# A change to a kernel

A Trainium2 kernel in Tile. Each change is traced through the code before it is run; then its result is given, and at the end why.

## The kernel

This version passes the check below. Parts that the changes do not touch are left out, as marked.

~~~python
from contextlib import ExitStack, nullcontext
import concourse.bass as bass
import concourse.tile as tile
from concourse import mybir
from concourse.masks import make_identity
from concourse._compat import with_exitstack
FP = mybir.dt.float32
U8 = mybir.dt.uint8
AF = mybir.ActivationFunctionType
ALU = mybir.AluOpType
AX = mybir.AxisListType
P = 128
C = 64
D = 512
DH = 1024
HEADS = 8
G = 4
T = G * P
KD = D // P
Q = 256
EPS = 1e-5
BIG = 3.4028234663852886e38
LA = LD = LG = 0.33
B11, B21, B22, T1, T2, T3, T4 = range(7)
ORDER = (B11, T1, T2, B21, T3, B22, T4)
RING = 20
@with_exitstack
def kernel_body(
    ctx: ExitStack,
    tc: tile.TileContext,
    x: bass.AP,
    adj: bass.AP,
    adjT: bass.AP,
    mask_j: bass.AP,
    mask_i: bass.AP,
    mask_grp: bass.AP,
    mask_col: bass.AP,
# ... lines 38 to 55 left out
):
    nc = tc.nc
    NT = x.shape[0]
    NPAIR = NT // P
    NGRP = NPAIR // G
    SCALE = 64 ** -0.5
    const = ctx.enter_context(tc.tile_pool(name="const", bufs=1))
    wring = ctx.enter_context(tc.tile_pool(name="wring", bufs=RING))
    xp = ctx.enter_context(tc.tile_pool(name="xp", bufs=3))
    big = ctx.enter_context(tc.tile_pool(name="big", bufs=8))
    sp = ctx.enter_context(tc.tile_pool(name="sp", bufs=3))
    work = ctx.enter_context(tc.tile_pool(name="work", bufs=7))
    grp = ctx.enter_context(tc.tile_pool(name="grp", bufs=2))
    small = ctx.enter_context(tc.tile_pool(name="small", bufs=4))
    dram = ctx.enter_context(tc.tile_pool(name="dram", bufs=1, space=bass.MemoryType.DRAM))
    ps_acc = ctx.enter_context(tc.tile_pool(name="ps_acc", bufs=4, space=bass.MemoryType.PSUM))
    ps_gt = ctx.enter_context(tc.tile_pool(name="ps_gt", bufs=4, space=bass.MemoryType.PSUM))
    ident = const.tile([P, P], FP, name="ident")
    make_identity(nc, ident)
    identc = const.tile([P, C], FP, name="identc")
    nc.vector.tensor_add(identc, ident[:, 0:C], ident[:, C:P])
    bones = const.tile([P, 2, C], FP, name="bones")
    nc.vector.memset(bones, 0.0)
    nc.vector.memset(bones[0:C, 0, :], 1.0)
    nc.vector.memset(bones[C:P, 1, :], 1.0)
    ones = const.tile([P, P], FP, name="ones")
    nc.vector.memset(ones, 1.0)
    eps_t = const.tile([P, 1], FP, name="eps_t")
    nc.vector.memset(eps_t, EPS)
    def in_turn(*engines):
        stack = ExitStack()
        for e in engines:
            stack.enter_context(tc.issue_after(
                next(i for i in reversed(nc.cur_bb.bb.instructions) if i.engine == e)
            ))
        return stack
    PE, DVE, ACT, POOL, SP = (
        getattr(mybir.EngineType, n) for n in ("PE", "DVE", "Activation", "Pool", "SP")
    )
    def load_group(q):
        g0 = q * 2 * G
        xg = xp.tile([P, G, D], FP, name=f"x_{q}", tag="x")
        xsrc = x[q * T : (q + 1) * T, :].rearrange("(p t) d -> t p d", t=P)
        if q == 0:
            nc.scalar.dma_start(out=xg[:, 0:2], in_=xsrc[:, 0:2])
        atc = grp.tile([P, G, C], FP, name=f"atc_{q}", tag="atc", bufs=3)
        nc.sync.dma_start(out=atc, in_=adjT[g0 : g0 + 2 * G].rearrange("(p g) e i -> (g e) p i", g=2))
        if q == 0:
            nc.sync.dma_start(out=xg[:, 2:4], in_=xsrc[:, 2:4])
        adn = grp.tile([P, G, C], FP, name=f"adn_{q}", tag="adn", bufs=2)
        nc.sync.dma_start(out=adn, in_=adj[g0 : g0 + 2 * G].rearrange("(p g) i e -> (g i) p e", g=2))
        g = dict(q=q, atc=atc, adn=adn, x=xg)
        if q > 0:
            wb = grp.tile([P, G, C], FP, name=f"wb_{q}", tag="wb", bufs=1)
            for h in range(2):
                nc.sync.dma_start(
                    out=wb[h * C : (h + 1) * C],
                    in_=adj[g0 : g0 + 2 * G, 0, :].rearrange("(p g) e -> g p e", g=2)[h].partition_broadcast(C),
                )
            nc.sync.dma_start(out=xg, in_=xsrc)
            g["wb"] = wb
            load_atx(g)
            load_masks(g)
        return g
    def load_atx(g):
        g0 = g["q"] * 2 * G
        atx = grp.tile([P, 2, C], FP, name=f"atx_{g['q']}", tag="atx", bufs=3)
        for h in range(2):
            nc.sync.dma_start(
                out=atx[h * C : (h + 1) * C],
                in_=adjT[g0 : g0 + 2 * G].rearrange("(a z) e i -> z e a i", z=4)[1 + h],
            )
        g["atx"] = atx
    def load_masks(g):
        q = g["q"]
        mj = grp.tile([P, 2, 2, C], U8, name=f"mj_{q}", tag="mj", bufs=3)
        for p in range(2):
            nc.sync.dma_start(
                out=mj[p * C : (p + 1) * C].rearrange("p a g j -> p (a g j)"),
                in_=mask_j[p, q * 2 * P : (q + 1) * 2 * P].partition_broadcast(C),
            )
        mr = grp.tile([P, G, C], U8, name=f"mr_{q}", tag="mr", bufs=3)
        for h in range(2):
            nc.sync.dma_start(
                out=mr[h * C : (h + 1) * C].rearrange("p a i -> p (a i)"),
                in_=mask_grp[h, q * G * C : (q + 1) * G * C].partition_broadcast(C),
            )
        g["mj"], g["mr"] = mj, mr
    first = load_group(0)
    def load_row(src, n, name):
        t = const.tile([P, n], FP, name=name)
        nc.gpsimd.dma_start(out=t, in_=src.partition_broadcast(P))
        return t
    def load_col(src, n, name):
        t = const.tile([P, n], FP, name=name)
        nc.gpsimd.dma_start(out=t, in_=src.rearrange("(c p) -> p c", p=P))
        return t
    b1_bc = load_row(b1, DH, "b1_bc")
    ga_col = load_col(gamma, DH // P, "ga_col")
    be_col = load_col(beta, DH // P, "be_col")
    b2_bc = load_row(b2, D, "b2_bc")
    gb1_col = load_col(gb1, KD, "gb1_col")
    gb2_col = load_col(gb2, KD, "gb2_col")
    gb3_bc = load_row(gb3, D, "gb3_bc")
    bo_bc = load_row(bout, D, "bo_bc")
    wa_bc = const.tile([P, D], FP, name="wa_bc")
    bw_bc = const.tile([P, D], FP, name="bw_bc")
    mcol8 = const.tile([P, NPAIR], U8, name="mcol8")
    nc.gpsimd.dma_start(out=mcol8, in_=mask_col)
    mcol = const.tile([P, NPAIR], FP, name="mcol")
    nc.vector.tensor_copy(mcol, mcol8)
    mi8 = const.tile([P, NPAIR], U8, name="mi8")
    nc.gpsimd.dma_start(out=mi8, in_=mask_i)
    mi = const.tile([P, NPAIR], FP, name="mi")
    nc.vector.tensor_copy(mi, mi8)
    class Weight:
        def __init__(self, src, col0, name, halves=1, scaled=False):
            self.src, self.col0, self.name, self.halves, self.scaled = src, col0, name, halves, scaled
            self.kept = []
        def quad_src(self, u, k, n):
            r0, c0 = (u * 2 + k) * 2 * P, self.col0 + n * Q
            return self.src[r0 : r0 + 2 * P, c0 : c0 + Q].rearrange("(c p) n -> p c n", p=P)
        def tile(self, what, q, u):
            return wring.tile([P, 2, Q], FP, name=f"{self.name}{what}_{q}_{u}", tag="wq")
        def load(self, q, what, u):
            t = self.tile(f"w{what}", q, u)
            if what < 3 and not self.scaled:
                k, n = ((0, 0), (1, 0), (1, 1))[what]
                nc.sync.dma_start(out=t, in_=self.quad_src(u, k, n))
            else:
                nc.sync.dma_start(out=t, in_=self.kept[u][what])
            return t
        def load_quads(self):
            quads = []
            for u in range(self.halves):
                b = {}
                for k, n in ((0, 0), (0, 1), (1, 1), (1, 0)):
                    b[k, n] = self.tile(f"b{k}{n}", 0, u)
                    nc.sync.dma_start(out=b[k, n], in_=self.quad_src(u, k, n))
                quads.append(b)
            return quads
        def make(self, quads, engine):
            got = [[None] * self.halves for _ in range(7)]
            to_keep = []
            for u, b in enumerate(quads):
                t1, t2, t3, t4 = (self.tile(f"t{n}", 0, u) for n in range(1, 5))
# ... lines 202 to 208 left out
                for what, t in (whole | made if self.scaled else made).items():
                    kept[what] = dram.tile([P, 2, Q], FP, name=f"{self.name}k{what}_{u}", tag=f"{self.name}k{what}_{u}")
# ... lines 211 to 218 left out
        def load_raw(self):
            self.raw = []
            for u in range(self.halves):
                t = big.tile([P, 4, 2, Q], FP, name=f"{self.name}r_{u}", tag="big")
                for n, (k, m) in enumerate(((0, 0), (0, 1), (1, 1), (1, 0))):
                    nc.sync.dma_start(out=t[:, n], in_=self.quad_src(u, k, m))
                self.raw.append(t)
        def scale(self):
            quads = []
            for u, raw in enumerate(self.raw):
                s = big.tile([P, 4, 2, Q], FP, name=f"{self.name}s_{u}", tag="big")
                b = {}
                for n, (k, m) in enumerate(((0, 0), (0, 1), (1, 1), (1, 0))):
                    for c in range(2):
                        f = (u * 2 + k) * 2 + c
                        nc.scalar.mul(s[:, n, c], raw[:, n, c], ga_col[:, f : f + 1])
                    b[k, m] = s[:, n]
                quads.append(b)
            return quads
        def beta_times(self):
            bb = sp.tile([P, DH // P, P], FP, name="bb", tag="s")
            nc.gpsimd.tensor_copy(bb, be_col.unsqueeze(2).to_broadcast([P, DH // P, P]))
            ps = ps_gt.tile([P, 2, Q], FP, name="bwps", tag="gt")
            for n in range(2):
                for c in range(DH // P):
                    u, k, kc = c // 4, c // 2 % 2, c % 2
                    nc.tensor.matmul(
                        ps[:, n, :], bb[:, c, :], self.raw[u][:, ((0, 1), (3, 2))[k][n], kc, :],
                        start=(c == 0 and n == 0), stop=(c == DH // P - 1), skip_group_check=True,
                    )
            nc.scalar.copy(bw_bc, ps.rearrange("p n f -> p (n f)"))
    w_1 = [Weight(W1T, n * D, f"w1{'ab'[n]}") for n in range(2)]
    w_2 = Weight(W2T, 0, "w2", halves=2, scaled=True)
    w_g = [Weight(t, 0, f"gw{'abc'[n]}") for n, t in enumerate((gW1, gW2, gW3))]
    w_q, w_k, w_v = (Weight(Wqkv, n * D, f"w{'qkv'[n]}") for n in range(3))
    w_o = Weight(Wout, 0, "wo")
    w_l1 = Weight(w, 0, "w")
    class Stream:
        def __init__(self, uses):
            self.todo = []
            for wt, q in uses:
                if q == 0:
                    self.todo.append((wt, q, None, 8 * wt.halves))
                else:
                    self.todo += [(wt, q, what, wt.halves) for what in ORDER]
            self.here = {}
            self.held = 0
        def pump(self):
            while self.todo and self.held + self.todo[0][3] <= RING:
                wt, q, what, n = self.todo.pop(0)
                self.held += n
                if q > 0:
                    self.here[wt, q, what] = [wt.load(q, what, u) for u in range(wt.halves)]
                elif wt is w_1[0]:
                    quads = wt.load_quads()
                    with in_turn(DVE):
                        self.here[wt, q] = wt.make(quads, nc.vector)
                else:
                    self.here[wt, q] = wt.make(wt.scale() if wt.scaled else wt.load_quads(), nc.gpsimd)
        def take(self, wt, q, what):
            self.pump()
            if q > 0:
                return self.here.pop((wt, q, what))
            return self.here[wt, q][what]
        def done(self, wt, q, what):
            if q > 0:
                self.held -= wt.halves
            elif what == ORDER[-1]:
                self.held -= 8 * wt.halves
            self.pump()
    def load_wa():
        a_bc = work.tile([P, D], FP, name="a_bc", tag="w")
        nc.gpsimd.dma_start(out=a_bc, in_=a.partition_broadcast(P))
        wr = []
        for c in range(KD):
            t = work.tile([P, D], FP, name=f"wr_{c}", tag="w")
            nc.sync.dma_start(out=t, in_=w[c * P : (c + 1) * P, :])
            wr.append(t)
        return a_bc, wr
    def make_wa(a_bc, wr):
        wa_col = small.tile([P, KD], FP, name="wa_col", tag="wa_col", bufs=1)
        for c in range(KD):
            nc.vector.scalar_tensor_tensor(
                wr[c], wr[c], 1.0, a_bc, ALU.mult, ALU.mult, accum_out=wa_col[:, c : c + 1]
            )
        dg = work.tile([P, KD, P], FP, name="wa_diag", tag="w")
        for c in range(KD):
            nc.vector.tensor_scalar_mul(dg[:, c, :], ident, wa_col[:, c : c + 1])
        return dg
    def spread_wa(dg):
        ps = ps_gt.tile([P, D], FP, name="wa_ps", tag="gt")
        nc.tensor.matmul(ps, ones, dg.rearrange("p c d -> p (c d)"), start=True, stop=True)
        nc.scalar.copy(wa_bc, ps)
    def bcast(t, n):
        return t.unsqueeze(2).to_broadcast([P, n, C])
    def row2(t, c0):
        return t[:, c0 : c0 + Q].unsqueeze(1).to_broadcast([P, 2, Q])
    def rstd(mv, n, key):
        rs = small.tile([P, n], FP, name=f"rs_{key}", tag="rs")
        nc.scalar.activation(rs, mv[:, :, 1], AF.Sqrt, bias=eps_t)
        nc.vector.reciprocal(rs, rs)
        return rs
    def layer_norm(xg, key):
        mv = small.tile([P, G, 2], FP, name=f"mv_{key}", tag="mv")
        for p in range(G):
            st = small.tile([P, 6], FP, name=f"st_{key}_{p}", tag="st")
            nc.vector.bn_stats(st, xg[:, p, :])
            nc.vector.bn_aggr(mv[:, p, :], st)
        rs = rstd(mv, G, key)
        for p in range(G):
            nc.vector.tensor_scalar(
                xg[:, p, :], xg[:, p, :], mv[:, p, 0:1], rs[:, p : p + 1], ALU.subtract, ALU.mult
            )
    def graph_T(src, mat, dst, duo, key):
        ps = [ps_gt.tile([P, 4, 2, C], FP, name=f"gt_{key}_{duo}_{g}", tag="gt") for g in range(2)]
        for c in range(4):
            for p in range(2):
                for f in range(2):
                    for g in range(2):
                        rows, c0 = slice(g * C, (g + 1) * C), c * P + f * C
                        nc.tensor.matmul(
                            ps[g][f * C : (f + 1) * C, c, p, :],
                            src(2 * duo + p)[rows, c0 : c0 + C],
                            mat[rows, 2 * duo + p, :],
                            start=True, stop=True,
                        )
        o = dst[:, :, duo * Q : (duo + 1) * Q].rearrange("p c (a g i) -> p c a g i", a=2, g=2)
        for g in range(2):
            nc.scalar.copy(o[:, :, :, g, :], ps[g])
    last_add = {}
    def behind(key):
        return tc.issue_after(last_add[key]) if key in last_add else nullcontext()
    class Left:
        def __init__(self, key):
            self.key = key
            self.t = big.tile([P, KD, T], FP, name=f"aT_{key}", tag="big")
        def quad(self, m, k):
            return self.t[:, 2 * k : 2 * k + 2, m * Q : (m + 1) * Q]
        def sums(self):
            s = sp.tile([P, 3, 2, Q], FP, name=f"s_{self.key}", tag="s")
            s1, s2, s4 = (s[:, n] for n in range(3))
            s3 = self.quad(1, 0)
            nc.vector.tensor_add(s1, s3, self.quad(1, 1))
            nc.vector.tensor_sub(s2, s1, self.quad(0, 0))
            nc.vector.tensor_sub(s3, self.quad(0, 0), s3)
            nc.vector.tensor_sub(s4, self.quad(0, 1), s2)
            self.left = {
                B11: self.quad(0, 0), B21: self.quad(0, 1), B22: s4, T4: self.quad(1, 1),
                T1: s1, T2: s2, T3: s3,
            }
            return self
    def product(acc, lefts, wt_q, what, first, last, flipped):
        ws = stream.take(*wt_q, what)
        n_k = 2 * len(lefts)
# ... lines 373 to 385 left out
    def multiply(lefts, wt_q, dst, key, flipped=False, res=None, stops=(3,)):
        acc = [ps_acc.tile([P, 2, Q], FP, name=f"{n}_{key}", tag="acc") for n in "ab"]
        def snap(ps, m, n, what):
            t = work.tile([P, 2, Q], FP, name=f"{what}_{key}", tag="w")
            if res is None:
                nc.scalar.copy(t, ps)
            else:
                nc.vector.tensor_add(t, ps, res(m, n))
            return t
        pa, pc = acc
        product(pa, lefts, wt_q, B11, True, False, flipped)
        s1 = snap(pa, 0, 0, "u1")
        if 1 in stops:
            yield
        product(pc, lefts, wt_q, T1, True, False, flipped)
        s5 = snap(pc, 1, 1, "u5")
        product(pa, lefts, wt_q, T2, False, False, flipped)
        s2 = snap(pa, 0, 1, "u2")
        if 3 in stops:
            yield
        pb = ps_acc.tile([P, 2, Q], FP, name=f"c_{key}", tag="acc")
        product(pb, lefts, wt_q, B21, True, True, flipped)
        nc.vector.tensor_add(dst(0, 0), pb, s1)
        product(pa, lefts, wt_q, T3, False, False, flipped)
        nc.vector.tensor_add(dst(1, 1), pa, s5)
        if 5 in stops:
            yield
        product(pc, lefts, wt_q, B22, False, True, flipped)
        last_add[key] = nc.vector.tensor_add(dst(0, 1), pc, s2).ins
        product(pa, lefts, wt_q, T4, False, True, flipped)
        if res is None:
            nc.scalar.copy(dst(1, 0), pa)
        else:
            nc.vector.tensor_add(dst(1, 0), pa, res(1, 0))
    def whole(gen):
        for _ in gen:
            pass
    def nat(t):
        return lambda m, n: t[:, 2 * m : 2 * m + 2, n * Q : (n + 1) * Q]
    def turned(t):
        return lambda m, n: t[:, 2 * n : 2 * n + 2, m * Q : (m + 1) * Q]
    def prepare(g):
        q, atc, adn = g["q"], g["atc"], g["adn"]
        ht = grp.tile([P, G, C], FP, name=f"ht_{q}", tag="ht", bufs=1)
        nc.vector.tensor_scalar(ht, atc, 0.0, None, ALU.not_equal)
        db = small.tile([P, 2, G], FP, name=f"db_{q}", tag="db")
        nc.vector.reduce_sum(db[:, 1], ht, axis=AX.X)
        hn = grp.tile([P, 2, G, C], FP, name=f"hn_{q}", tag="hn", bufs=1)
        deg = small.tile([P, G], FP, name=f"deg_{q}", tag="deg")
        rowsum = small.tile([P, G], FP, name=f"rowsum_{q}", tag="rowsum")
        def by_rows():
            nc.vector.tensor_scalar(hn[:, 0], adn, 0.0, None, ALU.not_equal)
            nc.vector.reduce_sum(deg, hn[:, 0], axis=AX.X)
            nc.vector.reduce_sum(rowsum, adn, axis=AX.X)
        if q == 0:
            d_ps = [ps_gt.tile([P, G], FP, name=f"dps_{q}_{h}", tag="gt") for h in range(2)]
            for p in range(G):
                for h in range(2):
                    rows = slice(h * C, (h + 1) * C)
                    nc.tensor.matmul(
                        d_ps[h][rows, p : p + 1], ht[rows, p, :], atc[rows, p, 0:1], start=True, stop=True
                    )
            for h in range(2):
                rows = slice(h * C, (h + 1) * C)
                nc.vector.tensor_copy(db[rows, 0], d_ps[h][rows])
        else:
            by_rows()
            nc.vector.tensor_mul(hn[:, 1], hn[:, 0], g["wb"])
            nc.vector.reduce_sum(db[:, 0], hn[:, 1], axis=AX.X)
        gt0 = small.tile([P, 2, G], FP, name=f"gt0_{q}", tag="gt0")
        nc.vector.tensor_scalar(gt0, db, 0.0, None, ALU.is_gt)
        inv = small.tile([P, 2, G], FP, name=f"inv_{q}", tag="inv")
        nc.vector.tensor_mul(inv, db, gt0)
        nc.vector.tensor_sub(inv, inv, gt0)
        nc.vector.tensor_scalar_add(inv, inv, 1.0)
        nc.vector.reciprocal(inv, inv)
        nc.vector.tensor_mul(inv, inv, gt0)
        cs = small.tile([P, G], FP, name=f"cs_{q}", tag="cs")
        g["cs"], g["rowsum"] = cs, rowsum
        dg = grp.tile([P, G, C], FP, name=f"dg_{q}", tag="dg", bufs=1)
        nc.vector.tensor_mul(dg, identc.unsqueeze(1).to_broadcast([P, G, C]), bcast(inv[:, 0], G))
        hb = grp.tile([P, G, C], FP, name=f"hb_{q}", tag="hb", bufs=1)
        nc.vector.tensor_mul(hb, ht, bcast(inv[:, 1], G))
        yield
        rb_ps = ps_gt.tile([P, G, C], FP, name=f"rbps_{q}", tag="gt")
# ... lines 471 to 474 left out
        rb = grp.tile([P, G, C], FP, name=f"rb_{q}", tag="rb", bufs=1)
        nc.scalar.copy(rb, rb_ps)
        sm = grp.tile([P, G, C], FP, name=f"smat_{q}", tag="smat", bufs=2)
        s_ps = [ps_gt.tile([P, G, C], FP, name=f"sps_{q}_{h}", tag="gt") for h in range(2)]
# ... lines 479 to 491 left out
    def prepare_masks(g):
        q = g["q"]
        mj, mr = g["mj"], g["mr"]
        neg = grp.tile([P, 2, 2, C], FP, name=f"neg_{q}", tag="neg", bufs=1)
# ... lines 496 to 500 left out
        m2 = grp.tile([P, G, C], FP, name=f"m2_{q}", tag="m2", bufs=1)
        nc.vector.tensor_mul(m2, mr, bcast(mcol[:, q * G : (q + 1) * G], G))
        adt = grp.tile([P, G, C], FP, name=f"adt_{q}", tag="adt", bufs=1)
# ... lines 504 to 506 left out
        nc.vector.scalar_tensor_tensor(adt, g["atc"], LG / LA, adt, ALU.mult, ALU.add)
        nc.vector.tensor_mul(adt, adt, m2)
        g["neg"], g["adt"] = neg, adt
    def first_half(g):
        q, xg = g["q"], g["x"]
        pair = lambda p: xg[:, p, :]
        left = Left(f"l0_{q}")
        for duo in range(2):
            graph_T(pair, g["sm"], left.t, duo, f"l0_{q}")
        left.sums()
        yield "c1"
        h = [big.tile([P, 2, DH], FP, name=f"h_{q}_{m}", tag="big") for m in range(2)]
        for n in range(2):
            for i, _ in enumerate(multiply(
                [left], (w_1[n], q),
                lambda m, k: h[m][:, :, n * D + k * Q : n * D + (k + 1) * Q],
                f"l0w1{n}_{q}",
                res=lambda m, k: row2(b1_bc, n * D + k * Q),
                stops=(3, 5) if q == 1 and n == 0 else (3,),
            )):
                yield f"w1{'ab'[n]}{i + 1}"
            yield "w1" + "ab"[n]
            if n == 0:
                st = small.tile([P, G, 2, 6], FP, name=f"sth_{q}", tag="sth", bufs=2)
            with behind(f"l0w1{n}_{q}"):
                for m in range(2):
                    hn = h[m][:, :, n * D : (n + 1) * D]
                    nc.scalar.activation(hn, hn, AF.Relu)
                    for p in range(2):
                        nc.vector.bn_stats(st[:, 2 * m + p, n, :], hn[:, p, :])
            if n == 0:
                if q > 0:
                    with behind(f"l0w10_{q}"):
                        residual(g)
                yield "resid"
        for m in range(2):
            mv = small.tile([P, 2, 2], FP, name=f"mvh_{q}_{m}", tag="mvh")
            for p in range(2):
                nc.vector.bn_aggr(mv[:, p, :], st[:, 2 * m + p].rearrange("p c s -> p (c s)"))
            rs = rstd(mv, 2, f"h_{q}_{m}")
            for p in range(2):
                nc.vector.tensor_scalar(
                    h[m][:, p, :], h[m][:, p, :], mv[:, p, 0:1], rs[:, p : p + 1], ALU.subtract, ALU.mult
                )
        yield "lnh"
        lefts = [Left(f"l0h{u}_{q}") for u in range(2)]
        for duo in range(2):
            for u in range(2):
                graph_T(
                    lambda p: h[p // 2][:, p % 2, u * D : (u + 1) * D], g["sm"], lefts[u].t, duo, f"l0h{u}_{q}"
                )
            if duo == 0:
                yield "c2a"
        if q == 0:
            with in_turn(DVE):
                residual(g)
        for left in lefts:
            left.sums()
        yield "c2b"
        gen = multiply(lefts, (w_2, q), nat(xg), f"l0w2_{q}", res=nat(xg))
        next(gen)
        yield "w21"
        whole(gen)
        layer_norm(xg, f"l0_{q}")
        s4 = small.tile([P, G], FP, name=f"s4_{q}", tag="s4")
        for p in range(G):
            prod = work.tile([P, D], FP, name=f"xwa_{q}_{p}", tag="w")
            nc.vector.scalar_tensor_tensor(
                prod, xg[:, p, :], 1.0, wa_bc, ALU.mult, ALU.mult, accum_out=s4[:, p : p + 1]
            )
        e = grp.tile([P, G, C], FP, name=f"e_{q}", tag="e", bufs=1)
        nc.vector.tensor_mul(e, identc.unsqueeze(1).to_broadcast([P, G, C]), bcast(s4, G))
        yield "w2"
        ss = ps_gt.tile([P, G, C], FP, name=f"ss_{q}", tag="gt")
        nc.tensor.matmul(
            ss.rearrange("p a i -> p (a i)"), bones.rearrange("p g j -> p (g j)"),
            e.rearrange("p a i -> p (a i)"), start=True, stop=True,
        )
        t = grp.tile([P, G, C], FP, name=f"t_{q}", tag="t", bufs=1)
# ... lines 586 to 589 left out
        nc.vector.tensor_mul(t, t, g["atc"])
        yield "ss"
        den = ps_gt.tile([P, G, C], FP, name=f"den_{q}", tag="gt")
        nc.tensor.matmul(
            den.rearrange("p a i -> p (a i)"), bones.rearrange("p g j -> p (g j)"),
            t.rearrange("p a i -> p (a i)"), start=True, stop=True,
        )
        rd = grp.tile([P, G, C], FP, name=f"rd_{q}", tag="rd", bufs=1)
        nc.vector.reciprocal(rd, den)
        nc.vector.tensor_mul(t, t, rd)
        yield "den"
        left = Left(f"l1_{q}")
        for duo in range(2):
            graph_T(pair, t, left.t, duo, f"l1_{q}")
        left.sums()
        yield "c3"
        y = big.tile([P, G, D], FP, name=f"y_{q}", tag="big")
        for _ in multiply([left], (w_l1, q), nat(y), f"l1w_{q}"):
            yield "p1"
        for p in range(G):
            nc.vector.scalar_tensor_tensor(
                xg[:, p, :], y[:, p, :], g["rowsum"][:, p : p + 1], xg[:, p, :], ALU.mult, ALU.add
            )
        layer_norm(xg, f"l1_{q}")
        yield "p2"
    def residual(g):
        for p in range(G):
            nc.vector.scalar_tensor_tensor(
                g["x"][:, p, :], g["x"][:, p, :], 2.0, b2_bc, ALU.mult, ALU.add
            )
            nc.vector.scalar_tensor_tensor(
                g["x"][:, p, :], bw_bc, g["cs"][:, p : p + 1], g["x"][:, p, :], ALU.mult, ALU.add
            )
    def second_half(g):
        q, xg = g["q"], g["x"]
        pair = lambda p: xg[:, p, :]
        left = Left(f"l2_{q}")
# ... lines 627 to 631 left out
        for _ in multiply([left], (w_g[0], q), turned(h1.t), f"l2a_{q}", flipped=True):
# ... lines 633 to 637 left out
        g2 = big.tile([P, G, D], FP, name=f"g2_{q}", tag="big")
        for _ in multiply([h1], (w_g[1], q), nat(g2), f"l2b_{q}"):
# ... lines 640 to 647 left out
        for c2 in range(2):
            ps = [ps_gt.tile([P, 2, G, C], FP, name=f"gth2_{q}_{c2}_{h}", tag="gt") for h in range(2)]
# ... lines 650 to 668 left out
        g3 = big.tile([P, G, D], FP, name=f"g3_{q}", tag="big")
        for n, _ in enumerate(multiply([h2], (w_g[2], q), nat(g3), f"l2c_{q}", stops=(3, 5))):
            yield f"l2c{n + 1}"
        yield "l2c"
        for duo in range(2):
            ps = [ps_gt.tile([P, D], FP, name=f"agg_{q}_{duo}_{p}", tag="gt") for p in range(2)]
            for h in range(2):
                for p in range(2):
                    rows = slice(p * C, (p + 1) * C)
                    mat = g["atc"][rows, 2 * duo + p, :] if p == h else g["atx"][rows, duo, :]
                    nc.tensor.matmul(
                        ps[p][h * C : (h + 1) * C, :], mat, g3[rows, 2 * duo + h, :], start=True, stop=True
                    )
            for p in range(2):
                xr = xg[:, 2 * duo + p, :]
                nc.vector.tensor_add(xr, ps[p], xr)
        layer_norm(xg, f"l2_{q}")
        yield "agg"
        left = Left(f"xT_{q}")
        for duo in range(2):
            ps = [ps_gt.tile([P, KD, 2, C], FP, name=f"xtp_{q}_{duo}_{h}", tag="gt") for h in range(2)]
            for c in range(KD):
                for p in range(2):
                    for h in range(2):
                        rows = slice(h * C, (h + 1) * C)
                        nc.tensor.transpose(
                            ps[h][:, c, p, :], xg[rows, 2 * duo + p, c * P : (c + 1) * P], identc[rows]
                        )
            o = left.t[:, :, duo * Q : (duo + 1) * Q].rearrange("p c (a g i) -> p c a g i", a=2, g=2)
            for h in range(2):
                nc.scalar.copy(o[:, :, :, h, :], ps[h])
        left.sums()
        yield "xT"
        qT = big.tile([P, KD, T], FP, name=f"qT_{q}", tag="big")
        for _ in multiply([left], (w_q, q), turned(qT), f"q_{q}", flipped=True):
# ... lines 704 to 707 left out
        kT = big.tile([P, KD, T], FP, name=f"kT_{q}", tag="big")
        for _ in multiply([left], (w_k, q), turned(kT), f"k_{q}", flipped=True):
# ... lines 710 to 713 left out
        v = big.tile([P, G, D], FP, name=f"v_{q}", tag="big")
        for _ in multiply([left], (w_v, q), nat(v), f"v_{q}"):
# ... lines 716 to 725 left out
        yield "ptp"
        left = Left(f"oT_{q}")
        for duo in range(2):
            attend(g, duo, pts[duo], v, left)
        yield "pv"
        left.sums()
        yield "osum"
        for n, _ in enumerate(multiply([left], (w_o, q), nat(xg), f"wo_{q}", res=nat(xg), stops=(1, 3))):
            yield f"o{n + 1}"
        yield "o"
        with behind(f"q_{q + 1}"):
            layer_norm(xg, f"l3_{q}")
            nc.sync.dma_start(
                out=out[q * T : (q + 1) * T, :].rearrange("(p t) d -> t p d", t=P), in_=xg
            )
        yield "ln3"
    def scores(g, duo, qT, kT):
        q = g["q"]
        ps = [ps_gt.tile([P, 512], FP, name=f"dot_{q}_{duo}_{h2}", tag="gt") for h2 in range(2)]
        for hc in range(4):
            for gg in range(2):
                for p in range(2):
                    t0, c0 = (2 * duo + p) * P + gg * C, (2 * hc + gg) * C
                    for h2 in range(2):
                        rows = slice(h2 * C, (h2 + 1) * C)
                        nc.tensor.matmul(
                            ps[h2][p * C : (p + 1) * C, c0 : c0 + C],
                            qT[rows, hc, t0 : t0 + C],
                            kT[rows, hc, t0 : t0 + C],
                            start=True,
                            stop=True,
                        )
        ds = []
        for h2 in range(2):
            key = f"{q}_{duo}_{h2}"
            d = work.tile([P, 8, C], FP, name=f"sm_{key}", tag="w")
            nc.vector.scalar_tensor_tensor(
                d.rearrange("p (c g) j -> p c (g j)", g=2),
                ps[h2].rearrange("p (c t) -> p c t", c=4),
                SCALE,
                g["neg"][:, duo].rearrange("p g j -> p (g j)").unsqueeze(1).to_broadcast([P, 4, P]),
                ALU.mult,
                ALU.add,
            )
            ds.append(d)
        return ds
    def softmax(g, duo, ds, h2s):
        for h2 in h2s:
            d, key = ds[h2], f"{g['q']}_{duo}_{h2}"
            mx = small.tile([P, 8], FP, name=f"mx_{key}", tag="mx")
            nc.vector.reduce_max(mx, d, axis=AX.X)
            nc.vector.tensor_sub(d, d, bcast(mx, 8))
            nc.scalar.activation(d, d, AF.Exp)
            sm = small.tile([P, 8], FP, name=f"sum_{key}", tag="sum")
            nc.vector.reduce_sum(sm, d, axis=AX.X)
            nc.vector.reciprocal(sm, sm)
            nc.vector.tensor_mul(d, d, bcast(sm, 8))
    def turn_probs(g, duo, probs):
        q = g["q"]
        ps = [ps_gt.tile([P, HEADS, C], FP, name=f"ptp_{q}_{duo}_{p}", tag="gt") for p in range(2)]
# ... lines 786 to 794 left out
        for p in range(2):
            pt = work.tile([P, HEADS, C], FP, name=f"pt_{q}_{duo}_{p}", tag="w")
# ... lines 797 to 801 left out
    def attend(g, duo, pts, v, left):
        q = g["q"]
        ps = [ps_acc.tile([P, 4, 2, C], FP, name=f"pv_{q}_{duo}_{gg}", tag="acc") for gg in range(2)]
        for hc in range(4):
            for p in range(2):
                for h2 in range(2):
                    hd = 2 * hc + h2
                    for gg in range(2):
                        rows = slice(gg * C, (gg + 1) * C)
                        nc.tensor.matmul(
                            ps[gg][h2 * C : (h2 + 1) * C, hc, p, :],
                            v[rows, 2 * duo + p, hd * C : (hd + 1) * C],
                            pts[p][rows, h2 * 4 + hc, :],
                            start=True,
                            stop=True,
                        )
        o4 = left.t[:, :, duo * Q : (duo + 1) * Q].rearrange("p c (a g i) -> p c a g i", a=2, g=2)
        for gg in range(2):
            nc.scalar.mul(o4[:, :, :, gg, :], ps[gg], LA)
    start = """
        a0.c1 a0.w1a1 a0.w1a rows0 a0.resid a0.w1b1 wa a0.w1b a0.lnh bw a0.c2a a0.c2b rows1 a0.w21 prep1 a1.c1 a0.w2
        a1.w1a1 a1.w1a2 a0.ss a1.w1a a1.resid a0.den a0.c3 a0.p1 a0.p2 a1.w1b1 a1.w1b a1.lnh
    """.split()
    order = """
        t.v1 a.c1 t.v b.gt t.soft a.w1a1 a.w1a t.soft2 a.resid b.l2a1 b.l2a a.w1b1 t.ptp a.w1b t.pv a.lnh t.osum
        b.l2b1 a.c2a b.l2b a.c2b b.gb3 load a.w21 b.gh a.w2 rows b.l2c1 b.l2c2 a.ss b.l2c t.o1 a.den t.o2 a.c3 b.agg t.o
        a.p1 b.xT a.p2 b.q1 b.q t.ln3 b.k1 prep b.k b.dots
    """.split()
    lag = {"a": 0, "b": 1, "t": 2}
    todo = []
    for what in start:
        who, dot, name = what.partition(".")
        if dot:
            todo.append((who[0], int(who[1:]), name))
        elif what[-1].isdigit():
            todo.append((what[:-1], int(what[-1]), None))
        else:
            todo.append((what, 0, None))
    for step in range(1, NGRP + 2):
        for what in order:
            who, dot, name = what.partition(".")
            key = (who, step - lag[who], name) if dot else (what, step + 1, None)
            if 0 <= key[1] < NGRP and key not in todo:
                todo.append(key)
    used = {
        ("a", "w1a"): w_1[0], ("a", "w1b"): w_1[1], ("a", "w2"): w_2, ("a", "p2"): w_l1, ("b", "l2a"): w_g[0],
        ("b", "l2b"): w_g[1], ("b", "l2c"): w_g[2], ("b", "q"): w_q, ("b", "k"): w_k, ("t", "v"): w_v,
        ("t", "o"): w_o,
    }
    stream = Stream([(used[who, name], q) for who, q, name in todo if (who, name) in used])
    groups, gens, preps = {0: first}, {}, {0: prepare(first)}
    next(preps[0])
    next(preps[0])
    stream.pump()
    with in_turn(SP):
        w_2.load_raw()
        wa_parts = load_wa()
    with in_turn(SP):
        load_atx(first)
        load_masks(first)
        groups[1] = load_group(1)
    for n, (who, q, name) in enumerate(todo):
        with in_turn(PE) if n < len(start) else nullcontext():
            if who == "load":
                if q > 1:
                    groups[q] = load_group(q)
            elif who == "rows":
                if q > 0:
                    preps[q] = prepare(groups[q])
                with behind(f"l0w2_{q - 1}") if q > 1 else in_turn(DVE):
                    next(preps[q])
            elif who == "prep":
                next(preps[q])
            elif who == "wa":
                with in_turn(DVE):
                    wa_parts = make_wa(*wa_parts)
            elif who == "bw":
                w_2.beta_times()
                spread_wa(wa_parts)
            else:
                if ("a" if who == "a" else "b", q) not in gens:
                    gens["a" if who == "a" else "b", q] = (first_half if who == "a" else second_half)(groups[q])
                did = next(gens["a" if who == "a" else "b", q])
                assert did == name, (did, name)
def kernel(
    x, adj, nodemask, L0_gnn_W1, L0_gnn_b1, L0_gnn_gamma, L0_gnn_beta, L0_gnn_W2, L0_gnn_b2,
    L1_gnn_w, L1_gnn_a, L2_gnn_W1, L2_gnn_b1, L2_gnn_W2, L2_gnn_b2, L2_gnn_W3, L2_gnn_b3,
    L3_gnn_W_qkv, L3_gnn_W_out, L3_gnn_b_out,
):
# ... lines 891 to 893 left out
    N, C_, D_ = np.shape(x)
# ... lines 895 to 900 left out
        adj=adj,
        adjT=np.asarray(adj).transpose(0, 2, 1),
        mask_j=duos.transpose(1, 0, 2, 3).reshape(2, n_pair * C),
        mask_i=duos.transpose(1, 3, 0, 2).reshape(P, n_pair),
        mask_grp=mask.reshape(n_pair, 2, C).transpose(1, 0, 2).reshape(2, n_pair * C),
        mask_col=mask.reshape(n_pair, P).T,
# ... lines 907 to 911 left out
        b2=L0_gnn_b2,
# ... lines 913 to 915 left out
        gb1=L2_gnn_b1,
        gW2=L2_gnn_W2,
        gb2=L2_gnn_b2,
        gW3=L2_gnn_W3,
        gb3=L2_gnn_b3,
        Wqkv=wqkv.reshape(D, 3 * D),
        Wout=L3_gnn_W_out,
        bout=L3_gnn_b_out,
# ... lines 924 to 926 left out
    for name, v in ins.items():
        v = np.ascontiguousarray(v)
        arrays[f"in_{name}_dram"] = v
        args[name] = nc.dram_tensor(
            f"in_{name}_dram", v.shape, mybir.dt.from_np(v.dtype), kind="ExternalInput"
        ).ap()
    args["out"] = nc.dram_tensor("out_0_dram", (N * C, D), FP, kind="ExternalOutput").ap()
# ... lines 934 to 938 left out
~~~

## The check

Each version is built for the chip and then run in the instruction-level simulator with its race detector on. The run must end, and the outputs must be finite and agree with the reference within bounds. A version can fail by a data race, a semaphore race, a deadlock, NaN or inf, wrong values, a read of memory that it has not written, or a refusal by the build. The simulator fills memory that was never written with NaN and refuses most reads of bytes that still belong to an earlier tile. Tile gives a tile its slot at its first write; tiles of one tag take their slots in the order in which the code first writes them, while other ready work may be reordered; a deadlock over slots is found when the kernel is built.

## Change 1, to the kernel above

~~~diff
--- before.py
+++ after.py
@@ -20,6 +20,7 @@
 Q = 256
 EPS = 1e-5
 BIG = 3.4028234663852886e38
+TINY = 1.1754943508222875e-38
 LA = LD = LG = 0.33
 B11, B21, B22, T1, T2, T3, T4 = range(7)
 ORDER = (B11, T1, T2, B21, T3, B22, T4)
@@ -72,8 +73,6 @@
     ps_gt = ctx.enter_context(tc.tile_pool(name="ps_gt", bufs=4, space=bass.MemoryType.PSUM))
     ident = const.tile([P, P], FP, name="ident")
     make_identity(nc, ident)
-    identc = const.tile([P, C], FP, name="identc")
-    nc.vector.tensor_add(identc, ident[:, 0:C], ident[:, C:P])
     bones = const.tile([P, 2, C], FP, name="bones")
     nc.vector.memset(bones, 0.0)
     nc.vector.memset(bones[0:C, 0, :], 1.0)
@@ -82,6 +81,8 @@
     nc.vector.memset(ones, 1.0)
     eps_t = const.tile([P, 1], FP, name="eps_t")
     nc.vector.memset(eps_t, EPS)
+    identc = const.tile([P, C], FP, name="identc")
+    nc.vector.tensor_add(identc, ident[:, 0:C], ident[:, C:P])
     def in_turn(*engines):
         stack = ExitStack()
         for e in engines:
@@ -96,16 +97,14 @@
         g0 = q * 2 * G
         xg = xp.tile([P, G, D], FP, name=f"x_{q}", tag="x")
         xsrc = x[q * T : (q + 1) * T, :].rearrange("(p t) d -> t p d", t=P)
-        if q == 0:
-            nc.scalar.dma_start(out=xg[:, 0:2], in_=xsrc[:, 0:2])
         atc = grp.tile([P, G, C], FP, name=f"atc_{q}", tag="atc", bufs=3)
         nc.sync.dma_start(out=atc, in_=adjT[g0 : g0 + 2 * G].rearrange("(p g) e i -> (g e) p i", g=2))
+        g = dict(q=q, atc=atc, x=xg)
         if q == 0:
-            nc.sync.dma_start(out=xg[:, 2:4], in_=xsrc[:, 2:4])
-        adn = grp.tile([P, G, C], FP, name=f"adn_{q}", tag="adn", bufs=2)
-        nc.sync.dma_start(out=adn, in_=adj[g0 : g0 + 2 * G].rearrange("(p g) i e -> (g i) p e", g=2))
-        g = dict(q=q, atc=atc, adn=adn, x=xg)
-        if q > 0:
+            for m in range(2):
+                nc.sync.dma_start(out=xg[:, 2 * m : 2 * m + 2], in_=xsrc[:, 2 * m : 2 * m + 2])
+        else:
+            load_adn(g)
             wb = grp.tile([P, G, C], FP, name=f"wb_{q}", tag="wb", bufs=1)
             for h in range(2):
                 nc.sync.dma_start(
@@ -117,6 +116,10 @@
             load_atx(g)
             load_masks(g)
         return g
+    def load_adn(g):
+        g0 = g["q"] * 2 * G
+        g["adn"] = grp.tile([P, G, C], FP, name=f"adn_{g['q']}", tag="adn", bufs=2)
+        nc.sync.dma_start(out=g["adn"], in_=adj[g0 : g0 + 2 * G].rearrange("(p g) i e -> (g i) p e", g=2))
     def load_atx(g):
         g0 = g["q"] * 2 * G
         atx = grp.tile([P, 2, C], FP, name=f"atx_{g['q']}", tag="atx", bufs=3)
@@ -153,21 +156,15 @@
     b1_bc = load_row(b1, DH, "b1_bc")
     ga_col = load_col(gamma, DH // P, "ga_col")
     be_col = load_col(beta, DH // P, "be_col")
-    b2_bc = load_row(b2, D, "b2_bc")
-    gb1_col = load_col(gb1, KD, "gb1_col")
-    gb2_col = load_col(gb2, KD, "gb2_col")
-    gb3_bc = load_row(gb3, D, "gb3_bc")
-    bo_bc = load_row(bout, D, "bo_bc")
     wa_bc = const.tile([P, D], FP, name="wa_bc")
     bw_bc = const.tile([P, D], FP, name="bw_bc")
+    mcol = const.tile([P, NPAIR], FP, name="mcol")
+    mi = const.tile([P, NPAIR], FP, name="mi")
     mcol8 = const.tile([P, NPAIR], U8, name="mcol8")
-    nc.gpsimd.dma_start(out=mcol8, in_=mask_col)
-    mcol = const.tile([P, NPAIR], FP, name="mcol")
-    nc.vector.tensor_copy(mcol, mcol8)
     mi8 = const.tile([P, NPAIR], U8, name="mi8")
-    nc.gpsimd.dma_start(out=mi8, in_=mask_i)
-    mi = const.tile([P, NPAIR], FP, name="mi")
-    nc.vector.tensor_copy(mi, mi8)
+    def load_masks_cols():
+        nc.gpsimd.dma_start(out=mcol8, in_=mask_col)
+        nc.gpsimd.dma_start(out=mi8, in_=mask_i)
     class Weight:
         def __init__(self, src, col0, name, halves=1, scaled=False):
             self.src, self.col0, self.name, self.halves, self.scaled = src, col0, name, halves, scaled
@@ -246,7 +243,10 @@
                         ps[:, n, :], bb[:, c, :], self.raw[u][:, ((0, 1), (3, 2))[k][n], kc, :],
                         start=(c == 0 and n == 0), stop=(c == DH // P - 1), skip_group_check=True,
                     )
+                    if kc == 1 and k == 1 and not (n == 1 and u == 1):
+                        yield
             nc.scalar.copy(bw_bc, ps.rearrange("p n f -> p (n f)"))
+            yield
     w_1 = [Weight(W1T, n * D, f"w1{'ab'[n]}") for n in range(2)]
     w_2 = Weight(W2T, 0, "w2", halves=2, scaled=True)
     w_g = [Weight(t, 0, f"gw{'abc'[n]}") for n, t in enumerate((gW1, gW2, gW3))]
@@ -313,19 +313,19 @@
         return t.unsqueeze(2).to_broadcast([P, n, C])
     def row2(t, c0):
         return t[:, c0 : c0 + Q].unsqueeze(1).to_broadcast([P, 2, Q])
-    def rstd(mv, n, key):
+    def rstd(mv, n, key, at=slice(None)):
         rs = small.tile([P, n], FP, name=f"rs_{key}", tag="rs")
-        nc.scalar.activation(rs, mv[:, :, 1], AF.Sqrt, bias=eps_t)
-        nc.vector.reciprocal(rs, rs)
+        nc.scalar.activation(rs[:, at], mv[:, at, 1], AF.Sqrt, bias=eps_t)
+        nc.vector.reciprocal(rs[:, at], rs[:, at])
         return rs
-    def layer_norm(xg, key):
+    def layer_norm(xg, key, pairs=range(G)):
         mv = small.tile([P, G, 2], FP, name=f"mv_{key}", tag="mv")
-        for p in range(G):
+        for p in pairs:
             st = small.tile([P, 6], FP, name=f"st_{key}_{p}", tag="st")
             nc.vector.bn_stats(st, xg[:, p, :])
             nc.vector.bn_aggr(mv[:, p, :], st)
-        rs = rstd(mv, G, key)
-        for p in range(G):
+        rs = rstd(mv, G, key, slice(pairs[0], pairs[-1] + 1))
+        for p in pairs:
             nc.vector.tensor_scalar(
                 xg[:, p, :], xg[:, p, :], mv[:, p, 0:1], rs[:, p : p + 1], ALU.subtract, ALU.mult
             )
@@ -425,7 +425,7 @@
     def turned(t):
         return lambda m, n: t[:, 2 * n : 2 * n + 2, m * Q : (m + 1) * Q]
     def prepare(g):
-        q, atc, adn = g["q"], g["atc"], g["adn"]
+        q, atc = g["q"], g["atc"]
         ht = grp.tile([P, G, C], FP, name=f"ht_{q}", tag="ht", bufs=1)
         nc.vector.tensor_scalar(ht, atc, 0.0, None, ALU.not_equal)
         db = small.tile([P, 2, G], FP, name=f"db_{q}", tag="db")
@@ -434,9 +434,14 @@
         deg = small.tile([P, G], FP, name=f"deg_{q}", tag="deg")
         rowsum = small.tile([P, G], FP, name=f"rowsum_{q}", tag="rowsum")
         def by_rows():
-            nc.vector.tensor_scalar(hn[:, 0], adn, 0.0, None, ALU.not_equal)
+            nc.vector.tensor_scalar(hn[:, 0], g["adn"], 0.0, None, ALU.not_equal)
             nc.vector.reduce_sum(deg, hn[:, 0], axis=AX.X)
-            nc.vector.reduce_sum(rowsum, adn, axis=AX.X)
+            nc.vector.reduce_sum(rowsum, g["adn"], axis=AX.X)
+        inv = small.tile([P, 2, G], FP, name=f"inv_{q}", tag="inv")
+        def inverse(dst, src):
+            nc.vector.tensor_scalar_max(dst, src, TINY)
+            nc.vector.reciprocal(dst, dst)
+            nc.vector.scalar_tensor_tensor(dst, src, 0.0, dst, ALU.is_gt, ALU.mult)
         if q == 0:
             d_ps = [ps_gt.tile([P, G], FP, name=f"dps_{q}_{h}", tag="gt") for h in range(2)]
             for p in range(G):
@@ -445,21 +450,15 @@
                     nc.tensor.matmul(
                         d_ps[h][rows, p : p + 1], ht[rows, p, :], atc[rows, p, 0:1], start=True, stop=True
                     )
+            inverse(inv[:, 1], db[:, 1])
             for h in range(2):
                 rows = slice(h * C, (h + 1) * C)
-                nc.vector.tensor_copy(db[rows, 0], d_ps[h][rows])
+                inverse(inv[rows, 0], d_ps[h][rows])
         else:
             by_rows()
             nc.vector.tensor_mul(hn[:, 1], hn[:, 0], g["wb"])
             nc.vector.reduce_sum(db[:, 0], hn[:, 1], axis=AX.X)
-        gt0 = small.tile([P, 2, G], FP, name=f"gt0_{q}", tag="gt0")
-        nc.vector.tensor_scalar(gt0, db, 0.0, None, ALU.is_gt)
-        inv = small.tile([P, 2, G], FP, name=f"inv_{q}", tag="inv")
-        nc.vector.tensor_mul(inv, db, gt0)
-        nc.vector.tensor_sub(inv, inv, gt0)
-        nc.vector.tensor_scalar_add(inv, inv, 1.0)
-        nc.vector.reciprocal(inv, inv)
-        nc.vector.tensor_mul(inv, inv, gt0)
+            inverse(inv, db)
         cs = small.tile([P, G], FP, name=f"cs_{q}", tag="cs")
         g["cs"], g["rowsum"] = cs, rowsum
         dg = grp.tile([P, G, C], FP, name=f"dg_{q}", tag="dg", bufs=1)
@@ -517,11 +516,12 @@
         yield "c1"
         h = [big.tile([P, 2, DH], FP, name=f"h_{q}_{m}", tag="big") for m in range(2)]
         for n in range(2):
+            late = q == 0 and n == 0 or q == 1
             for i, _ in enumerate(multiply(
                 [left], (w_1[n], q),
                 lambda m, k: h[m][:, :, n * D + k * Q : n * D + (k + 1) * Q],
                 f"l0w1{n}_{q}",
-                res=lambda m, k: row2(b1_bc, n * D + k * Q),
+                res=None if late else lambda m, k: row2(b1_bc, n * D + k * Q),
                 stops=(3, 5) if q == 1 and n == 0 else (3,),
             )):
                 yield f"w1{'ab'[n]}{i + 1}"
@@ -531,12 +531,16 @@
             with behind(f"l0w1{n}_{q}"):
                 for m in range(2):
                     hn = h[m][:, :, n * D : (n + 1) * D]
+                    if late:
+                        nc.gpsimd.tensor_add(
+                            hn, hn, b1_bc[:, n * D : (n + 1) * D].unsqueeze(1).to_broadcast([P, 2, D])
+                        )
                     nc.scalar.activation(hn, hn, AF.Relu)
                     for p in range(2):
                         nc.vector.bn_stats(st[:, 2 * m + p, n, :], hn[:, p, :])
             if n == 0:
                 if q > 0:
-                    with behind(f"l0w10_{q}"):
+                    with behind(f"l0w10_{q}") if q > 1 else in_turn(DVE):
                         residual(g)
                 yield "resid"
         for m in range(2):
@@ -555,6 +559,8 @@
                 graph_T(
                     lambda p: h[p // 2][:, p % 2, u * D : (u + 1) * D], g["sm"], lefts[u].t, duo, f"l0h{u}_{q}"
                 )
+                if q == 0 and u == 0:
+                    next(bw_parts)
             if duo == 0:
                 yield "c2a"
         if q == 0:
@@ -567,6 +573,8 @@
         next(gen)
         yield "w21"
         whole(gen)
+        if q == 0:
+            spread_wa(wa_parts)
         layer_norm(xg, f"l0_{q}")
         s4 = small.tile([P, G], FP, name=f"s4_{q}", tag="s4")
         for p in range(G):
@@ -601,10 +609,11 @@
         left = Left(f"l1_{q}")
         for duo in range(2):
             graph_T(pair, t, left.t, duo, f"l1_{q}")
-        left.sums()
         yield "c3"
+        with behind(f"wo_{q - 2}"):
+            left.sums()
         y = big.tile([P, G, D], FP, name=f"y_{q}", tag="big")
-        for _ in multiply([left], (w_l1, q), nat(y), f"l1w_{q}"):
+        for _ in multiply([left], (w_l1, q), nat(y), f"l1w_{q}", stops=(5,)):
             yield "p1"
         for p in range(G):
             nc.vector.scalar_tensor_tensor(
@@ -682,8 +691,9 @@
             for p in range(2):
                 xr = xg[:, 2 * duo + p, :]
                 nc.vector.tensor_add(xr, ps[p], xr)
-        layer_norm(xg, f"l2_{q}")
         yield "agg"
+        with behind(f"wo_{q - 1}") if q < NGRP - 1 else nullcontext():
+            layer_norm(xg, f"l2_{q}")
         left = Left(f"xT_{q}")
         for duo in range(2):
             ps = [ps_gt.tile([P, KD, 2, C], FP, name=f"xtp_{q}_{duo}_{h}", tag="gt") for h in range(2)]
@@ -734,10 +744,11 @@
             yield f"o{n + 1}"
         yield "o"
         with behind(f"q_{q + 1}"):
-            layer_norm(xg, f"l3_{q}")
-            nc.sync.dma_start(
-                out=out[q * T : (q + 1) * T, :].rearrange("(p t) d -> t p d", t=P), in_=xg
-            )
+            o = out[q * T : (q + 1) * T, :].rearrange("(p t) d -> t p d", t=P)
+            for pairs in (range(G),) if q < NGRP - 1 else (range(2), range(2, G)):
+                layer_norm(xg, f"l3_{q}_{pairs[0]}", pairs)
+                at = slice(pairs[0], pairs[-1] + 1)
+                nc.sync.dma_start(out=o[:, at], in_=xg[:, at])
         yield "ln3"
     def scores(g, duo, qT, kT):
         q = g["q"]
@@ -819,8 +830,10 @@
         for gg in range(2):
             nc.scalar.mul(o4[:, :, :, gg, :], ps[gg], LA)
     start = """
-        a0.c1 a0.w1a1 a0.w1a rows0 a0.resid a0.w1b1 wa a0.w1b a0.lnh bw a0.c2a a0.c2b rows1 a0.w21 prep1 a1.c1 a0.w2
-        a1.w1a1 a1.w1a2 a0.ss a1.w1a a1.resid a0.den a0.c3 a0.p1 a0.p2 a1.w1b1 a1.w1b a1.lnh
+        a0.c1 a0.w1a1 a0.w1a rows0 a0.resid a0.w1b1 a0.w1b a0.lnh bw a0.c2a a0.c2b rows1 a0.w21 prep1 wa a1.c1 a0.w2
+        a1.w1a1 a1.w1a2 a0.ss a1.w1a a0.den a0.c3 a1.resid a0.p1 a0.p2 a1.w1b1 a1.w1b a1.lnh b0.gt b0.l2a1 b0.l2a
+        b0.l2b1 a1.c2a b0.l2b a1.c2b b0.gb3 load2 a1.w21 b0.gh a1.w2 rows2 b0.l2c1 b0.l2c2 b0.l2c a1.ss b0.agg
+        a1.den a1.c3 a1.p1 b0.xT a1.p2
     """.split()
     order = """
         t.v1 a.c1 t.v b.gt t.soft a.w1a1 a.w1a t.soft2 a.resid b.l2a1 b.l2a a.w1b1 t.ptp a.w1b t.pv a.lnh t.osum
@@ -850,18 +863,27 @@
     }
     stream = Stream([(used[who, name], q) for who, q, name in todo if (who, name) in used])
     groups, gens, preps = {0: first}, {}, {0: prepare(first)}
-    next(preps[0])
+    with in_turn(DVE):
+        next(preps[0])
     next(preps[0])
     stream.pump()
     with in_turn(SP):
+        load_adn(first)
         w_2.load_raw()
-        wa_parts = load_wa()
-    with in_turn(SP):
+    with in_turn(SP, POOL):
         load_atx(first)
         load_masks(first)
         groups[1] = load_group(1)
+        wa_parts = load_wa()
+        b2_bc = load_row(b2, D, "b2_bc")
+        load_masks_cols()
+        gb1_col = load_col(gb1, KD, "gb1_col")
+        gb2_col = load_col(gb2, KD, "gb2_col")
+        gb3_bc = load_row(gb3, D, "gb3_bc")
+        bo_bc = load_row(bout, D, "bo_bc")
+    bw_parts = w_2.beta_times()
     for n, (who, q, name) in enumerate(todo):
-        with in_turn(PE) if n < len(start) else nullcontext():
+        with in_turn(PE) if n < todo.index(("b", 0, "gt")) else nullcontext():
             if who == "load":
                 if q > 1:
                     groups[q] = load_group(q)
@@ -875,9 +897,11 @@
             elif who == "wa":
                 with in_turn(DVE):
                     wa_parts = make_wa(*wa_parts)
+                    nc.vector.tensor_copy(mcol, mcol8)
+                    nc.vector.tensor_copy(mi, mi8)
             elif who == "bw":
-                w_2.beta_times()
-                spread_wa(wa_parts)
+                next(bw_parts)
+                next(bw_parts)
             else:
                 if ("a" if who == "a" else "b", q) not in gens:
                     gens["a" if who == "a" else "b", q] = (first_half if who == "a" else second_half)(groups[q])
~~~

### Trace

1. Hunks in order.
- `TINY` constant; `identc` moved after `eps_t`.
- `load_group`: both x halves of group 0 on SP; `adn` (bufs=2) moves to `load_adn`.
- `b2_bc`, `gb*`, `bo_bc`, `mcol8`, `mi8` loaded later; `mcol`/`mi` copies move to step `wa`.
- `beta_times` becomes a generator: holds `bwps` (tag gt), `bb` (tag s), `raw` (tag big) longer.
- `rstd`/`layer_norm` take a subset of pairs.
- `prepare`: `g["adn"]` read late; `inverse` replaces `gt0`, reads `d_ps` from PSUM.
- `late`: b1 added on GpSimd to `h`; residual ordering for q=1.
- `next(bw_parts)` in the c2 loop; `spread_wa` after W2.
- "c3" yields before `sums`; `stops=(5,)`; l2 norm after "agg".
- Last group: norm and store in halves.
- `start` list, prologue order, range of `in_turn(PE)`.

2. `inverse`: does a zero degree produce inf? `tensor_scalar_max(dst, src, TINY)` gives 1.1755e-38, whose reciprocal is 8.5e37, below 3.4e38. `(src is_gt 0) * dst` is then 0. A negative src also gives 0 and a positive one gives 1/src, matching the `gt0` chain. For q=0, `inv[:, 1]` comes from `db[:, 1]` and `inv[rows, 0]` from `d_ps[h][rows]` for rows 0:64 and 64:128, so all of `inv` is written. `db[:, 0]` stays unwritten for q=0, and no printed line reads it. The Trainium skill, "PSUM — Partial Sum Buffer", allows a VectorE instruction one tensor input from PSUM; the third instruction has one, with `dst` in SBUF on the same partitions.

3. `beta_times` yields: `kc == 1 and k == 1` holds at c=3 and c=7. That gives n=0 c=3, n=0 c=7, n=1 c=3; n=1 c=7 is excluded; one more follows `scalar.copy(bw_bc, ...)`. Four yields. Calls: two in `bw`, one at duo 0 u 0, one at duo 1 u 0. Four, so no StopIteration. The fourth call writes `bw_bc` before `residual(g)` for q=0 reads it.

4. Can interleaved `graph_T` matmuls with `start=True` clear the bits of `bwps`? `bwps` is [P,2,256] fp32, 2048 bytes, one bank of its own. The same page says a first matmul clears only the bank holding its output. The n=1 columns keep the clear bits left at c=0, n=0, so their first matmul overwrites. Tag gt has 4 slots: `bwps` plus 2 for a `graph_T`; the next pair gets slots as the ACT copies finish, and those copies do not depend on `bwps`.

5. Tag big, 8 slots, with `raw` held longer. W2 needs 16 of RING 20, so `scale()` is traced when w1b finishes: raw 2, `aT_l0_0`, h 2, s 2, total 7. `aT_l0_0` is released after w1b's last product. At c2a: raw 2, s 2, h 2, lefts 2, exactly 8. Both raw tiles are last read by the fourth `next`, before `a1.c1` asks for a slot. Tag s, 3 slots: `bb` is last read before the two `left.sums()`, and `a1.c1` takes the third.

6. Tag w, 7 slots. `a_bc` and four `wr` now stay until `wa`, through w1a, w1b and w21, leaving 2 slots for three snaps. Is there a cycle? In w1a and w1b, `u2` waits for a slot; `pb` (third acc slot of 4) does not depend on `u2`; `tensor_add(dst(0, 0), pb, s1)` releases `u1`; `u2` then runs, and T3 follows. In w21, `pb` lies behind prep1 and `a1.c1` on PE. Those need `rows1` (traced before w21), gt, big and s slots, none held by `u2`. `dst(0, 0)` writes `xg[:, 0:2, 0:256]` and `u2` reads `xg[:, 0:2, 256:512]`: disjoint bytes, so the release of `u1` stands. `wa_diag` follows `u2` in tag order and gets a slot once the `wr` tiles are consumed by `make_wa`. The chain resolves, with little slack.

7. `a_bc` is queued by `in_turn(SP, POOL)` behind the GpSimd `make` of w1b, and the first snaps follow it in tag order. That `make` needs wring slots, 16 of 20, and SP loads traced earlier; nothing there waits on a snap.

8. Moved names. `b2_bc`, `gb1_col`, `gb2_col`, `gb3_bc`, `bo_bc`, `bw_parts` are bound in `kernel_body` before the todo loop starts any generator. `wa_parts` is rebound to `dg` at `wa`, before `a0.w2` calls `spread_wa`; `wa_bc` is written there and read by the `s4` loop a few lines later. `load_adn(first)` precedes `load_group(1)`, so `adn_0` comes before `adn_1`. The call of `by_rows` for q=0 and the call of `prepare_masks` are left out; printed, `rows0` is a third `next(preps[0])` after `load_adn`, and `mcol`/`mi` are written at `wa`, before every b step.

9. `late` is true for (q=0, n=0) and q=1. The old path added `res` to quadrants (0,0), (1,1), (0,1) through the snaps and (1,0) at the end: each element of `h` once. The new path adds `b1_bc[:, n*512:(n+1)*512]` once to `hn` [P,2,512], before `Relu` reads the same bytes. All three GpSimd operands are SBUF; the PSUM snaps go to `nc.scalar.copy`. For q=1 that work is traced at `a1.resid` and `a1.lnh`, after all four quadrants are written.

10. Generator names. a0: c1 w1a1 w1a resid w1b1 w1b lnh c2a c2b w21 w2 ss den c3 p1 p2. a1 has the extra w1a2 and the same tail. b0: gt l2a1 l2a l2b1 l2b gb3 gh l2c1 l2c2 l2c agg xT, the same sequence as `order`. `stops=(5,)` yields once, one "p1". `load2` and `rows2` parse to the keys step 1 would add, and `key not in todo` drops the duplicates. They need NGRP of at least 3; the input shape is not printed.

11. Stream order: w1a0, w1b0, w2_0, w1a1, wl1_0, w1b1, gwa0, gwb0, w2_1, gwc0, wl1_1, then q0, k0. Each multiply starts after the previous one has ended, except in the steady order, where `t.o` finishes before `a.p1` and `b.xT` takes no weight. Each entry fits: at most 16, and gwc0 enters once w2_1 holds 12 or fewer.

12. `behind(f"wo_{q - 2}")` at `a.p1` and `behind(f"wo_{q - 1}")` at `b.xT` point at `t.o` of the same step, traced earlier. The remaining wo products were queued before, and need neither `sums` of l1 nor the l2 norm. For q=0 and 1 the missing keys give `nullcontext`. The transposes in xT read `xg` after the moved norm.

13. Last group: pairs 0..1 then 2..3. `at` is 0:2, then 2:4; `mv[:, at, 1]` and `rs[:, p : p + 1]` touch only the written columns of fresh tiles. The stores `o[:, 0:2]` and `o[:, 2:4]` cover all 512 rows without overlap.

14. No printed line gives a certain fault. The possible ones, in order: a slot deadlock at tag w during `a0.w21`, closed by `tensor_add(dst(0, 0), pb, s1)` releasing `u1`; tag big at exactly 8 in c2; an early read of `mcol` or `g["adn"]` from lines left out, closed as far as printed by the copies at `wa` and `load_adn(first)` before the loop. The forecast is a pass.

Verdict before the run: it passes the check (chance of passing: 75 in 100).

### Result

The version passed the check.

## Why change 1 passed

A near version read memory that it had not written, or went out of bounds:

~~~text
RuntimeError: Attempt to read data for sbuf tensor wa_bc_113 (id: 16) accessed memory that's uninitialized
~~~

From that version to this one:

~~~diff
--- before.py
+++ after.py
@@ -574,4 +574,6 @@
         yield "w21"
         whole(gen)
+        if q == 0:
+            spread_wa(wa_parts)
         layer_norm(xg, f"l0_{q}")
         s4 = small.tile([P, G], FP, name=f"s4_{q}", tag="s4")
@@ -830,5 +832,5 @@
     start = """
         a0.c1 a0.w1a1 a0.w1a rows0 a0.resid a0.w1b1 a0.w1b a0.lnh bw a0.c2a a0.c2b rows1 a0.w21 prep1 wa a1.c1 a0.w2
-        wps a1.w1a1 a1.w1a2 a0.ss a1.w1a a0.den a0.c3 a1.resid a0.p1 a0.p2 a1.w1b1 a1.w1b a1.lnh b0.gt b0.l2a1 b0.l2a
+        a1.w1a1 a1.w1a2 a0.ss a1.w1a a0.den a0.c3 a1.resid a0.p1 a0.p2 a1.w1b1 a1.w1b a1.lnh b0.gt b0.l2a1 b0.l2a
         b0.l2b1 a1.c2a b0.l2b a1.c2b b0.gb3 load2 a1.w21 b0.gh a1.w2 rows2 b0.l2c1 b0.l2c2 b0.l2c a1.ss b0.agg
         a1.den a1.c3 a1.p1 b0.xT a1.p2
@@ -898,6 +900,4 @@
                     nc.vector.tensor_copy(mcol, mcol8)
                     nc.vector.tensor_copy(mi, mi8)
-            elif who == "wps":
-                spread_wa(wa_parts)
             elif who == "bw":
                 next(bw_parts)
~~~

The easiest place to break was `wa_bc`. The passing kernel wrote it in step `bw`, after `wa` and well before `a0.w2`. The change moves `wa` behind `prep1`, so `spread_wa` had to move too. Its `nc.scalar.copy(wa_bc, ps)` is the only printed write. The only printed read is `prod, xg[:, p, :], 1.0, wa_bc` in the `s4` loop, which is traced inside step `a0.w2`, between `yield "w21"` and `yield "w2"`.

The rule comes from the code and the message: a read sees only a write traced before it, so the position of a step in `start` decides what exists. The lines `if q == 0: spread_wa(wa_parts)` stand after `whole(gen)` and before the `s4` loop. By then `wa`, two entries before `a0.w2`, has rebound `wa_parts` to `dg`.

The near version lacked those lines and called `spread_wa` from a step `wps` listed directly after `a0.w2`. The read for group 0 was then traced before the write. The message names `wa_bc_113` as uninitialized but not the instruction; it is likely the first `s4` read. On a chip that version would likely compute `s4` of group 0 from stale SBUF bytes (not run). The simulator pass settles nothing about the chip.

The trace in hindsight. Step 8 decided it: `wa_bc` is written before the `s4` loop reads it, though step 14 omitted that risk.

Step 5, "Both raw tiles are last read by the fourth `next`", is false: `raw[0]` is last read at n=1, c=3, in the third; only `raw[1]` reaches the fourth.

Step 12, "For q=0 and 1 the missing keys give `nullcontext`", is false at `b.xT`: for q=1 the key is `wo_0`, set at `t.o` earlier in that step; only q=0 misses there.

Step 11, "except in the steady order", names an exception that does not exist: in `order` too each multiply ends before the next one starts (`b.l2c` before `t.o1`, `t.o` before `a.p1`, `a.p2` before `b.q1`).

Step 7 rested on the left-out part of `make`, step 8 on left-out calls for `mcol` and `g["adn"]`, step 10 on left-out yields and NGRP. The pass settles these, and the slot doubts on tags w and big, for the build and simulator.

To carry over. When a change moves a one-time setup step in a schedule list that drives generators, find the yield interval that holds the first read of the tile it writes, and check that the write is traced before that read. A step listed after a name is traced after everything up to that name's `yield`.
